# Transformer layer: distance-biased attention, output projection, block-quantized SiLU feed-forward, layer norms

A Trainium2 kernel in raw Bass for eight cores, and a series of changes to it. Each change is traced through the code, then its result is given.

The kernel runs one transformer layer over 2048 tokens of width 1024: attention, an output projection with layer norm, and a gated SiLU feed-forward part whose activations are quantized in blocks of 16. Each instruction is registered through `op`, which gives it a time `at` and, if it signals a semaphore, a token; every engine's list is sorted by `(at, seq)`, and an assert in `op` lets a wait name only an operation that comes earlier in that order. Attention is cut into units of one head pair and 512 queries, 16 steps apart; tensor forms scores and value products, scalar takes exponentials, vector empties `ps_ab`, and `put_norm` sends the softmax sums through DRAM before the final multiply into `attnT`. `job_w` computes 16 row tiles in nine `wrow` buffers, with `w_free` as the token that gives a row back, while `job_g` and `job_d` use `hb`, `hq` and `hqT`, which lie partly over the same bytes as the rows. Semaphore counts behind the tokens are what order engines and DMAs against each other.

## The inputs

The reference program's inputs, by name, type and shape, before any split over the cores:

~~~text
L0_attn_x: float32 [8, 2048, 1024]
L0_attn_Wq: float32 [1024, 1024]
L0_attn_bq: float32 [1024]
L0_attn_Wk: float32 [1024, 1024]
L0_attn_bk: float32 [1024]
L0_attn_Wv: float32 [1024, 1024]
L0_attn_bv: float32 [1024]
L0_attn_Wo: float32 [1024, 1024]
L0_attn_bo: float32 [1024]
L0_attn_alpha: float32 []
L0_ffn_w_gate: float32 [2816, 1024]
L0_ffn_w_up: float32 [2816, 1024]
L0_ffn_w_down: float32 [1024, 2816]
~~~

## The kernel

This version passes the check below. Parts that the changes do not touch are left out, as marked.

~~~python
import numpy as np
import concourse.bass as bass
import concourse.mybir as mybir
from concourse.bass_utils import run_bass_kernel_spmd
from contextlib import ExitStack
F32 = mybir.dt.float32
BF16 = mybir.dt.bfloat16
U16 = mybir.dt.uint16
AF = mybir.ActivationFunctionType
ALU = mybir.AluOpType
AX = mybir.AxisListType
T = 2048
D = 1024
NP = 8
NTT = T // 128
NCT = D // 128
QC = 512
NQC = T // QC
I_FF = 2816
HF = I_FF // 2
NIT = I_FF // 128
EPS = 1e-5
S_MUL = 2.0 ** 63 / 6.0
S_MIN = 1e-12 * 2.0 ** 63
X_MUL = (1.0 - 2.0 ** -24) * 2.0 ** -63
Q_MUL = 2.0 ** 63
class Sem:
    def __init__(self, nc, es, name):
        self.h = es.enter_context(nc.semaphore(name))
        self.n = 0
class Tok:
    def __init__(self, sem, at, seq):
        self.sem = sem
        self.at = at
        self.seq = seq
        self.val = None
class Prog:
    ENGS = ("tensor", "vector", "scalar", "gpsimd", "sync")
    def __init__(self):
        self.ops = {e: [] for e in self.ENGS}
        self.own = {}
        self.seq = 0
    def op(self, eng, at, fn, waits=(), sem=None, k=1, signal=True):
        self.seq += 1
        if sem is None and signal:
            sem = self.own[eng]
        tok = Tok(sem, at, self.seq) if sem is not None else None
        waits = [t for t in waits if t is not None]
        for t in waits:
            assert (t.at, t.seq) < (at, self.seq), (eng, t.at, at)
        self.ops[eng].append((at, self.seq, fn, waits, sem, k, tok))
        return tok
    def finish(self):
        for eng in self.ENGS:
            self.ops[eng].sort(key=lambda o: (o[0], o[1]))
            for (_, _, _, _, sem, k, tok) in self.ops[eng]:
                if sem is not None:
                    sem.n += k
                    tok.val = sem.n
# ... lines 60 to 73 left out
def build_program():
    nc = bass.Bass("TRN2", target_bir_lowering=False)
    dram = lambda n, s, dt=F32, kind="ExternalInput": nc.dram_tensor(n, s, dt, kind=kind).ap()
# ... lines 77 to 101 left out
    with es:
# ... lines 103 to 106 left out
        BASE = 16384
        KB = 1024
        def sb(name, cols, dt, off):
            size = cols * (4 if dt == F32 else 2)
            assert off % 32 == 0 and BASE + off + size <= 229344, (name, off, size)
            return nc.alloc_sbuf_tensor_at(name, [128, cols], dt, offset=BASE + off).ap()
        O_C = 0
        O_X = 17 * KB
        O_AT = O_X + 32 * KB
        O_R1 = O_AT + 32 * KB
        O_R2 = O_R1 + 44 * KB
        O_EV = O_R2 + 48 * KB
        O_QZ = O_EV + 10 * KB
        bqs = sb("bqs", NCT, F32, O_C)
        bq8 = sb("bq8", NCT, F32, O_C + 32)
        bks = sb("bks", NCT, F32, O_C + 64)
        aneg = sb("aneg", 1, F32, O_C + 96)
        nhalf = sb("nhalf", 1, F32, O_C + 128)
        stat = sb("stat", 64, F32, O_C + 384)
        one33 = sb("one33", 128, BF16, O_C + 640)
        bo33 = sb("bo33", D, BF16, O_C + 1 * KB)
        bvb = sb("bvb", D, F32, O_C + 5 * KB)
        tab = sb("tab", 1944, F32, O_C + 9 * KB)
        xT = sb("xTs", NCT * T, BF16, O_X).rearrange("p (q c t) -> p q c t", q=NQC, t=QC)
        attnT = sb("attnT", NP * T, BF16, O_AT).rearrange("p (c t) -> p c t", t=T)
# ... lines 132 to 134 left out
        VW = NTT * 4 * 144
        Vt = [sb("V0", VW, BF16, O_R1 + 16 * KB), sb("V1", VW, BF16, O_R2)]
        VV = [v.rearrange("p (k n d) -> p k n d", n=4, d=144) for v in Vt]
        KT = [sb("KT0", T, BF16, O_R1 + 34 * KB), sb("KT1", T, BF16, O_R2 + 18 * KB)]
        QR = [[sb(f"Q{i}{n}", QC, BF16, o + n * KB) for n in range(4)]
              for i, o in enumerate((O_R2 + 22 * KB, O_R2 + 26 * KB, O_R1 + 38 * KB))]
        PTR = 5
        PT = [sb(f"PT{i}", 2 * QC, BF16, O_R2 + (30 + 2 * i) * KB) for i in range(PTR)]
        SD = [sb(f"SD{i}", 2 * QC, F32, O_R2 + (40 + 4 * i) * KB) for i in range(2)]
        AVs = [[sb(f"AV{h}{i}", QC, F32, O_EV + (4 * i + 2 * h) * KB) for h in range(2)]
               for i in range(2)]
        recD = sb("recD", QC, F32, O_EV + 8 * KB)
        cD = sb("cD", 8, F32, O_C + 192)
        cR = sb("cR", 8, F32, O_C + 224)
        wst = [sb(f"wst{i}", HF, F32, O_QZ + 5632 * i) for i in range(2)]
        wqo = [sb(f"wqo{i}", HF, BF16, O_QZ + 11264 + 2816 * i) for i in range(2)]
        wtr = [sb(f"wtr{i}", HF, BF16, O_QZ + 16896 + 2816 * i) for i in range(2)]
        qr = sb("qr", 88, F32, O_QZ + 22528)
        qs = sb("qs", 88, F32, O_QZ + 22880)
        ring = [sb(f"ring{i}", D, F32, O_X + 4 * KB * i) for i in range(4)]
        wo = sb("wos", NCT * D, BF16, O_X + 16 * KB).rearrange("p (c d) -> p c d", d=D)
        wdT = sb("wdT", NIT * D, BF16, O_X + 20 * KB).rearrange(
            "p (q i d) -> p q i d", i=NIT, d=128)
        wgT = sb("wgT", NIT * D, BF16, O_R1).rearrange("p (n c i) -> p n c i", c=NCT, i=128)
        wuT = sb("wuT", NIT * D, BF16, O_R1 + 44 * KB).rearrange(
            "p (n c i) -> p n c i", c=NCT, i=128)
        O_Z = O_R1 + 88 * KB
# ... lines 162 to 164 left out
        hq = [sb(f"hq{i}", HF, BF16, O_Z + 20992 + 2816 * i) for i in range(2)]
        hqT = [sb(f"hqT{i}", I_FF, BF16, O_Z + 26624 + 5632 * i).rearrange(
            "p (i t) -> p i t", t=128) for i in range(2)]
        wrow = [sb(f"wrow{i}", D, F32, O_QZ + 4 * KB * i) for i in range(5)] + ring
        W_SLOT = [5, 6, 7, 8] + [(0, 1, 2, 3, 4, 5)[k % 6] for k in range(NTT - 4)]
        assert O_QZ == O_Z + 14 * KB
        stat2 = sb("stat2", 64, F32, O_C + 3 * KB)
        sg = [sb(f"sg{i}", QC, F32, O_C + 5 * KB + 2 * KB * i) for i in range(2)]
        x1q = [sb(f"x1q{i}", D, BF16, O_C + 9 * KB + 2 * KB * i) for i in range(2)]
        junk = sb("junk", D, BF16, O_C + 13 * KB)
        fr = sb("fr", 88, F32, O_C + 15 * KB)
        fs = sb("fs", 88, F32, O_C + 15 * KB + 384)
        ps = es.enter_context(nc.psum_tensor("ps", [128, 4096], F32)).ap()
        sc_ps = [ps[:, 1024 * i:1024 * (i + 1)] for i in range(3)]
# ... lines 179 to 182 left out
        TE, DV, AC, PO, SP = "tensor", "vector", "scalar", "gpsimd", "sync"
        op = p.op
        def quant_chain(src, xn, o, F, r, s):
            nb = F // 16
            blk = lambda a: a.rearrange("p (b k) -> p b k", k=16)
            bc = lambda a: a.unsqueeze(2).broadcast_to([128, nb, 16])
            r, s = r[:, 0:nb], s[:, 0:nb]
            hi = xn.bitcast(U16)[:, 1::2]
            u = o.bitcast(U16)
            k = F / 1024.0
            return [
                (1.22 * k, lambda e: e.tensor_reduce(
                    out=r, in_=blk(src), axis=AX.X, op=ALU.max, apply_absolute_value=True)),
                (0.22, lambda e: e.tensor_scalar(
                    out=s, in0=r, scalar1=S_MUL, scalar2=S_MIN, op0=ALU.mult, op1=ALU.max)),
                (0.56 * k, lambda e: e.reciprocal(out=r, in_=s)),
                (1.23 * k, lambda e: e.scalar_tensor_tensor(
                    out=blk(xn), in0=blk(src), scalar=X_MUL, in1=bc(r),
                    op0=ALU.mult, op1=ALU.mult)),
                (0.69 * k, lambda e: e.tensor_scalar(
                    out=u, in0=hi, scalar1=32.0, scalar2=None, op0=ALU.add)),
                (0.43 * k, lambda e: e.tensor_scalar(
                    out=u, in0=u, scalar1=0xFFC0, scalar2=None, op0=ALU.bitwise_and)),
                (1.23 * k, lambda e: e.scalar_tensor_tensor(
                    out=blk(o), in0=blk(o), scalar=Q_MUL, in1=bc(s),
                    op0=ALU.mult, op1=ALU.mult)),
            ]
# ... lines 210 to 213 left out
        def load_x(c, a):
            t_x[c] = op(PO, a, lambda e: e.dma_start(
                out=xT[:, c], in_=xT_h[c].rearrange("p (c t) -> p c t", t=QC)),
                sem=d_x[c], k=16)
        def load_qk(hp, a, free):
            s = hp % 2
            for w, h in ((0, wq_h), (1, wk_h)):
                t_w[hp] = op(PO, a, lambda e, w=w, h=h: e.dma_start(
                    out=wqk[s][w], in_=h[hp].rearrange("p (c m) -> p c m", m=128)),
                    [free], sem=d_w[s], k=16)
        def load_v(g, a, free):
            t_v[g] = op(PO, a, lambda e: e.dma_start(
                out=wvs, in_=wv_h[g].rearrange("p (c m) -> p c m", m=512)),
                [free], sem=d_v, k=16)
# ... lines 228 to 245 left out
                out=bof[r0:r0 + 1, :], in_=bo_h), [t_x[0]], sem=d_o, k=16)
        iota = lambda c0, pat, base, cm: op(
            PO, -97, lambda e: e.iota(out=tab[:, c0[0]:c0[1]], pattern=pat, base=base,
                                      channel_multiplier=cm,
                                      allow_small_or_imprecise_dtypes=True))
        iota((0, 384), [[1, 384]], -128, -1)
        iota((384, 896), [[1, 512]], 0, 0)
        iota((896, 1408), [[-1, 512]], 511, 0)
        iota((1408, 1664), [[-1, 256]], 255, 0)
        iota((1664, 1920), [[1, 256]], 0, 0)
        iota((1920, 1932), [[128, 12]], 128, -1)
        op(PO, -97, lambda e: e.memset(nhalf, -0.5))
        t_i = iota((1932, 1944), [[128, 12]], 1, 1)
        for v in Vt:
            t_one = op(DV, -95.5, lambda e, v=v: e.memset(
                v.rearrange("p (k d) -> p k d", d=72)[:, :, 64:72], 1.0))
        op(DV, -95.5, lambda e: e.memset(one33, 1.0))
        op(DV, -95.5, lambda e: e.tensor_scalar(
            out=bq8, in0=bqs, scalar1=0.125, scalar2=None, op0=ALU.mult), [t_c])
        t1 = op(DV, -95.5, lambda e: e.tensor_scalar(
            out=aneg, in0=aneg, scalar1=-1.0, scalar2=None, op0=ALU.mult), [t_c])
        t2 = op(DV, -95.5, lambda e: e.scalar_tensor_tensor(
            out=tab, in0=tab, scalar=-1.0, in1=tab, op0=ALU.mult, op1=ALU.max), [t_i])
        t3 = op(AC, -95, lambda e: e.activation(
            out=tab, in_=tab, func=AF.Exp, scale=aneg[:, 0:1]), [t1, t2])
        t_tab = op(DV, -94, lambda e: e.tensor_scalar(
            out=tab[:, 384:1920], in0=tab[:, 384:1920], scalar1=0.125, scalar2=None,
            op0=ALU.mult), [t3])
        toep = tab[:, 0:384]
        strB = tab[:, 384:896]
# ... lines 276 to 288 left out
        NU = len(units)
        def at(u, j):
            return 16 * u + j
        steps = {}
        for u, (hp, qc) in enumerate(units):
# ... lines 294 to 297 left out
        BUF = [(j - (j > 7)) % 2 for j in range(16)]
        durs = []
        def dv(a, dur, fn, waits):
            durs.append((a, dur))
            return op(DV, a, fn, waits)
        first_jobs = []
        for c in range(NQC):
# ... lines 305 to 328 left out
        PB, DB = 4, 5
# ... lines 330 to 339 left out
        def put_proj(job, keys, bi=PB):
# ... lines 341 to 398 left out
            if kind == "V" and g == 0 and tt == NTT - 1:
                load_v(1, ke + 0.1, tok)
        def score(u, kt, half, n, q0, q1, out, a, need, signal):
            hp, r0 = units[u][0], 64 * half
            return op(TE, a, lambda e: e.matmul(
                out=out, lhsT=KT[hp % 2][r0:r0 + 64, kt * 128:(kt + 1) * 128],
                rhs=QR[u % 3][n][r0:r0 + 64, q0:q1], start=True, stop=True,
                tile_position=(r0, 0)), need, signal=signal)
# ... lines 407 to 467 left out
        def put_exp(u, j):
            hp, qc = units[u]
            st = steps[u][j]
            exp_put.add((u, j))
            tok, a0 = s_tok[(u, j)]
            k0 = max(ex_last[0] + 0.02, at(u, j) + 1.0, a0 + 0.05)
            ri = pt_n[0] % PTR
            pt_n[0] += 1
            if pt_free[ri] is not None:
                k0 = max(k0, pt_free[ri].at + 0.02)
            ex_last[0] = k0
            need = [tok, pt_free[ri], t_tab]
            if st[0] == "D":
                f = op(AC, k0, lambda e: e.activation(
                    out=PT[ri], in_=SD[j // 8], func=AF.Exp), need)
                sd_exp[j // 8] = f
            else:
# ... lines 485 to 490 left out
                else:
                    for i in range(2):
                        m = 1 - i if j == 3 else i
                        scl = (sclB if j == 3 else sclA)[:, m:m + 1]
                        part = lambda t, i=i: t.rearrange("p (h q) -> p h q", h=2)[
                            :, :, 256 * i:256 * i + 256]
                        f = op(AC, k0, lambda e, scl=scl, part=part: e.activation(
                            out=part(PT[ri]), in_=part(src), func=AF.Exp, scale=scl),
                            need if i == 0 else [], signal=i == 1)
                free_tok[BUF[j]], free_at[BUF[j]] = [f], k0
            g = hp // 4
            first, last = j == 0, j == 15
            need = [f] + [v_tok[(g, k)] for k in st[1:]] + [t_one if u == 0 and first else None]
            ka = max([k0 + (2.6 if first else 0.5), av_at[0] + 0.02]
                     + [t.at + 0.02 for t in need if t is not None])
            if first and u > 0:
                need = need + evac[u - 1]
                ka = max([ka] + [t.at + 0.02 for t in evac[u - 1]])
            if st[0] == "N":
                prods = [(h, st[1], 512 * h, 0, 512) for h in range(2)]
            else:
                q0 = 256 if j in (3, 15) else 0
                prods = [(h, k, 512 * h + 256 * i if st[0] == "F" else 256 * h + 512 * i, q0, 256)
                         for i, k in enumerate(st[1:]) for h in range(2)]
            for i, (h, k, c0, q0, w) in enumerate(prods):
                tok = op(TE, ka, lambda e, h=h, k=k, c0=c0, q0=q0, w=w: e.matmul(
                    out=ps_ab[h][:, q0:q0 + w], lhsT=VV[g][:, k, hp % 4, 8 * h:8 * h + 128],
                    rhs=PT[ri][:, c0:c0 + w], start=first, stop=j > 12,
                    skip_group_check=True), need if i == 0 else [], signal=i == len(prods) - 1)
            av_at[0] = ka
            pt_free[ri] = tok
            av_last[hp] = tok
            if last:
                put_norm(u, ka, tok)
        d_n1 = sem("dN1")
        d_n2 = sem("dN2")
        d_n3 = sem("dN3")
        d_n4 = sem("dN4")
        recip = [None]
        def put_norm(u, ka, av):
            hp, qc = units[u]
            s = u % 2
            ev = []
            for half in range(2):
                ev.append(dv(ka + 0.1 + 0.01 * half, 0.68, lambda e, half=half: e.tensor_copy(
                    out=AVs[s][half], in_=ps_ab[half]), [av, norm.get(u - 2)]))
            evac[u] = ev
            for half, row in enumerate((64, 56)):
                t1 = op(PO, ka + 0.5, lambda e, half=half, row=row: e.dma_start(
                    out=den_d[s:s + 1, half * QC:(half + 1) * QC],
                    in_=AVs[s][half][row:row + 1, :]), ev, sem=d_n1, k=16)
            t2 = op(PO, ka + 0.6, lambda e: e.dma_start(
                out=cD, in_=den_d[s].rearrange("(p j) -> p j", j=8)), [t1, recip[0]],
                sem=d_n2, k=16)
            kr = ka + 8.0 if u < NU - 1 else ka + 19.0
            t3 = dv(kr, 0.15, lambda e: e.reciprocal(out=cR, in_=cD), [t2, rec_st[0]])
            recip[0] = t3
            t4 = op(PO, kr + 0.1, lambda e: e.dma_start(
                out=rec_d[s].rearrange("(p j) -> p j", j=8), in_=cR), [t3], sem=d_n3, k=16)
            rec_st[0] = t4
            for half in range(2):
                t5 = op(PO, kr + 0.2, lambda e, half=half: e.dma_start(
                    out=recD[64 * half:64 * half + 64, :],
                    in_=rec_d[s:s + 1, half * QC:(half + 1) * QC].broadcast_to([64, QC])),
                    [t4, norm.get(u - 1)], sem=d_n4, k=16)
            km = ka + 18.0 if u < NU - 1 else ka + 33.0
            for half in range(2):
                lo = slice(64 * half, 64 * half + 64)
                norm[u] = dv(km + 0.1 * half, 0.68, lambda e, half=half, lo=lo: e.tensor_tensor(
                    out=attnT[lo, hp, qc * QC:(qc + 1) * QC], in0=AVs[s][half][lo, :],
                    in1=recD[lo, :], op=ALU.mult), [t5])
        rec_st = [None]
        for i, job in enumerate(first_jobs):
            put_proj(job, [-48.0 + 2.0 * i] * 8, bi=(4, 5, 0, 1, 2, 3)[i % 6])
        for i in range(2):
            free_tok[i] = bfree[2 * i][0] + bfree[2 * i + 1][0]
            free_at[i] = max(bfree[2 * i][1], bfree[2 * i + 1][1])
        exps = [(u, j) for u in range(NU) for j in range(16)]
        xi = 0
        def drain(cond):
            nonlocal xi
            while cond():
                put_exp(*exps[xi])
                xi += 1
        seq = []
        for u in range(NU):
            for j in range(16):
                if steps[u][j][0] != "D":
                    seq.append((at(u, j) - 0.98, "S", u, j))
            n = len(jobs[u])
            for i, job in enumerate(jobs[u]):
                b_ = at(u, 4 * (i * 4 // n) + 0.6)
                seq.append((b_, "P", job, [b_ + x for x in (0, 0, 0, 1, 1, 1, 2, 2)]))
        seq.sort(key=lambda t: t[0])
        for nominal, kind, a_, b_ in seq:
            if kind == "P":
                put_proj(a_, b_)
            else:
                drain(lambda: free_at[BUF[b_]] > 1e8
                      or a_ > 0 and b_ % 4 == 0 and (a_ - 1, 8 * (b_ // 8) + 7) not in exp_put)
                put_score(a_, b_, nominal)
        drain(lambda: xi < len(exps))
        A_END = ex_last[0] + 4.0
# ... lines 594 to 608 left out
        U_US, P_US = 1.27, 0.95
# ... lines 610 to 635 left out
        def w_load(k, a):
            src, _, F = chunks[k]
            loads[k] = op(SP, a, lambda e: e.dma_start(out=wst[k % 2][:, 0:F], in_=src),
                          [w_read.get(k - 2), t_x[3] if k < 2 else None],
                          sem=d_wl[k % 2], k=16)
# ... lines 641 to 665 left out
        W_DONE = cur + 5.0
# ... lines 667 to 670 left out
        SLOT = 0.222
        gate = t_attn + [prev] + t_ws + [av_last[NP - 1]]
        pe_gate = list(free_tok[0]) + list(free_tok[1])
        started = set()
        def fop(eng, a, fn, waits=(), sem=None, k=1, signal=True):
            waits = list(waits)
            if eng not in started:
                started.add(eng)
                waits += gate if eng == SP else pe_gate
            return op(eng, a, fn, waits, sem=sem, k=k, signal=signal)
        d_wo = sem("dWO")
        t_pj = proj_last["all"]
        t_wo = op(PO, at(30, 9), lambda e: e.dma_start(
            out=wo, in_=wo_h.rearrange("p (c d) -> p c d", d=D)), [t_pj], sem=d_wo, k=16)
        SEG = [(0, 4), (4, 4), (8, 3), (11, 4), (15, 4), (19, 3)]
# ... lines 686 to 714 left out
            def __init__(self, ready, ops, done):
                self.ready = ready
                self.ops = ops
                self.toks = []
                self.done = done
                self.end = None
            def step(self):
                dur, fn, extra = self.ops[len(self.toks)]
                a = max(dve[0], self.ready)
                tk = fop(DV, a, fn, [self.toks[-1] if self.toks else fchain[0]] + extra())
                fchain[0] = tk
                self.toks.append(tk)
                dve[0] = a + dur
                if len(self.toks) == len(self.ops):
                    self.end = dve[0]
                    queue.remove(self)
                    self.done(tk, dve[0])
        def fill(until):
            while queue:
                c = queue[0]
                a = max(dve[0], c.ready)
                if a + c.ops[len(c.toks)][0] * 0.5 > until:
                    return
                c.step()
        def urgent(t, dur, fn, waits):
            fill(t)
            a = max([t, dve[0]] + [w.at + 0.001 for w in waits if w is not None])
            tk = fop(DV, a, fn, waits)
            dve[0] = a + dur
            return tk, a + dur
        def force(c, n):
            while len(c.toks) < n:
                queue[0].step()
        junk_tok = [None]
        ln_n = [0]
        def layer_norm(x, t, tk):
# ... lines 751 to 759 left out
            ts = lambda o, i, m, b_: (lambda e: e.tensor_scalar(
                out=c(o), in0=c(i), scalar1=m, scalar2=b_, op0=ALU.mult, op1=ALU.add))
            tt = lambda o, i, j, f: (lambda e: e.tensor_tensor(
                out=c(o), in0=c(i), in1=j, op=f))
            g1 = fop(PO, t, ts(2, 0, -1.0 / D, 0.0), [a2])
            g2 = fop(PO, t, ts(3, 1, 1.0 / D, EPS), [g1])
            g3 = fop(PO, t, tt(4, 2, c(2), ALU.mult), [g2])
            g4 = fop(PO, t, tt(5, 3, c(4), ALU.subtract), [g3])
            g5 = fop(PO, t, tt(6, 5, nhalf, ALU.pow), [g4])
            g6 = fop(PO, t, tt(7, 2, c(6), ALU.mult), [g5])
            n = fop(AC, t + 2.4, lambda e: e.activation(
                out=x, in_=x, func=AF.Identity, scale=c(6), bias=c(7)), [g6])
            return n, t + 3.7
        ln_w = [0]
        ln_done = [None] * 4
        def layer_norm_w(x, tk):
            o = 16 * (ln_w[0] % 4)
            ln_w[0] += 1
            c = lambda i, j=1: stat2[:, o + i:o + i + j]
            for h in range(2):
                tk, t = urgent(dve[0], 0.6, lambda e, h=h: e.bn_stats(
                    out=c(6 * h, 6), in_=x[:, 512 * h:512 * h + 512]), [tk, ln_done[o // 16]])
            tk, t = urgent(t, 0.1, lambda e: e.bn_aggr(out=c(12, 2), in_=c(0, 12)), [tk])
            tk, t = urgent(t, 0.1, lambda e: e.tensor_scalar(
                out=c(0), in0=c(12), scalar1=-1.0, scalar2=None, op0=ALU.mult), [tk])
            tk, t = urgent(t, 0.1, lambda e: e.tensor_scalar(
                out=c(1), in0=c(13), scalar1=EPS, scalar2=None, op0=ALU.add), [tk])
            tk = fop(PO, t + 0.05, lambda e: e.tensor_tensor(
                out=c(14), in0=c(1), in1=nhalf, op=ALU.pow), [tk])
            tk = fop(PO, t + 0.06, lambda e: e.tensor_tensor(
                out=c(15), in0=c(0), in1=c(14), op=ALU.mult), [tk])
            t += 1.0
            n = fop(AC, t + 0.05, lambda e: e.activation(
                out=x, in_=x, func=AF.Identity, scale=c(14), bias=c(15)), [tk])
            ln_done[o // 16] = n
            return n, t + 1.3
        y_free = [(None, 0.0), (None, 0.0)]
        y_n = [0]
        pe = [X0]
        w_free = {i: None for i in range(9)}
        x1_st = {}
        w_last = [None]
        def job_w(tt):
            s = W_SLOT[tt]
            row = wrow[s]
            if tt < 4:
                a = at(30, 1)
                ld = op(SP, a, lambda e: e.dma_start(out=row, in_=x_r[tt]),
                        [t_pj], sem=d_wl2[s], k=16)
            else:
                a = max(X0 - 8.0, pe[0] - 12.0,
                        w_free[s].at + 0.01 if w_free[s] else 0.0)
                ld = op(SP, a, lambda e: e.dma_start(out=row, in_=x_r[tt]),
                        [w_free[s]] if w_free[s] else [prev] + t_ws, sem=d_wl2[s], k=16)
            y = y_n[0] % 2
            y_n[0] += 1
            t0 = max(pe[0], y_free[y][1] + 0.01, a + 0.1)
            ya = ps_y[y]
            need = [t_wo, y_free[y][0], norm[NU - 4 + tt // 4], t_bo]
            for c in range(2):
                fop(TE, t0, lambda e, c=c: e.matmul(
                    out=ya[:, c * 512:(c + 1) * 512], lhsT=one33[0:33, :],
                    rhs=bo33[0:33, c * 512:(c + 1) * 512], start=True, stop=False),
                    need if c == 0 else [], signal=False)
            for i in range(NCT):
                for c in range(2):
                    last = i == NCT - 1 and c == 1
                    tk = fop(TE, t0, lambda e, i=i, c=c: e.matmul(
                        out=ya[:, c * 512:(c + 1) * 512],
# ... lines 829 to 843 left out
        def take_ring():
            s = ring_n[0] % 3
            ring_n[0] += 1
            old = ring_user[s]
            if old is None:
                return s, w_free[6 + s]
            if isinstance(old, Chain):
                force(old, 5)
                return s, old.toks[4]
            return s, old
        x1_chain = {}
        x1q_tr = {}
        xt_last = {}
        xt_at = {}
        def start_x1(tt, t):
            s, fr_ = take_ring()
            row = ring[1 + s]
            sv, ts = x1_st[tt]
            a = max(t, ts - 2.0, fr_.at + 0.01, sv.at + 0.01)
            ld = fop(SP, a, lambda e: e.dma_start(out=row, in_=x1_r[tt]),
                     [fr_, sv], sem=d_rl[s], k=16)
            q = tt % 2
            if tt >= 2:
                force(x1_chain[tt - 2], 7)
            def done_(tok, t_):
                b_ = max([t_ + 0.05] + ([xt_last[tt - 2].at + 0.01] if tt >= 2 else []))
                x1q_tr[tt] = fop(SP, b_, lambda e: e.dma_start_transpose(
                    out=x1qT[q], in_=x1q[q]), [tok, xt_last.get(tt - 2)],
                    sem=d_xt[q], k=16)
                xt_at[tt] = b_ + 6.0
            ch = quant_chain(row, row, x1q[q], D, fr, fs)
            ex = [lambda: [ld], lambda: [], lambda: [], lambda: [],
                  lambda: [x1q_tr.get(tt - 2)], lambda: [], lambda: []]
            c = Chain(max(a, ts) + 5.0, [(d, f, x) for (d, f), x in zip(ch, ex)], done_)
            queue.append(c)
            x1_chain[tt] = c
            ring_user[s] = c
        HB_WAS = ((), (0,), (0, 1))
        HQ_WAS = ((1, 2), (2,))
        HQT_WAS = ((3, 4), (4,))
        g_n = [0]
        h_n = [0]
        h_chain = [None, None, None]
        silu_tok, mul_tok = {}, {}
        hq_tr = {}
        hq_at = {}
        hcs = {}
        d_last = {}
        def segment(tt, ci, xt):
            n0, nn = SEG[ci]
            n_ = g_n[0]
            g_n[0] += 1
            g = n_ % 2
            F = nn * 128
            half = ci // 3
            c0 = (n0 - 11 * half) * 128
            if ci % 3 == 0:
                h_n[0] += 1
                if h_chain[(h_n[0] - 1) % 3] is not None:
                    force(h_chain[(h_n[0] - 1) % 3], 5)
            hs = (h_n[0] - 1) % 3
            t0 = pe[0]
            for k_, (wT, pst, tw) in enumerate(((wgT, ps_g, t_wg), (wuT, ps_u, t_wu))):
                for i in range(NCT):
                    need = []
                    if i == 0:
                        need = [xt, tw[ci], silu_tok.get(n_ - 2) if k_ == 0
                                else mul_tok.get(n_ - 2)]
                        t0 = max([t0] + [w.at + 0.001 for w in need if w is not None])
                    last = i == NCT - 1
                    tk = fop(TE, t0, lambda e, i=i, wT=wT, pst=pst: e.matmul(
                        out=pst[g][:, 0:F], lhsT=x1qT[tt % 2][:, i, :],
                        rhs=wT[:, n0:n0 + nn, i, :], start=(i == 0),
                        stop=(i == NCT - 1)), need, signal=last)
                if k_ == 0:
                    tg = tk
                t0 += 8 * SLOT * F / 512
            pe[0] = t0
            mo = mul_tok.get(n_ - 2)
            si = fop(AC, max(t0 - 8 * SLOT * F / 512 + 0.05, mo.at + 0.01 if mo else 0),
                     lambda e: e.activation(
                out=sg[g][:, 0:F], in_=ps_g[g][:, 0:F], func=AF.Silu), [tg, mo])
            silu_tok[n_] = si
            ch_ = h_chain[hs]
            old = [ch_.toks[4]] if ch_ is not None else gate + [w_free[i] for i in HB_WAS[hs]]
            mu, t = urgent(t0 + 0.05, 0.68 * F / 512, lambda e: e.tensor_tensor(
                out=hb[hs][:, c0:c0 + F], in0=sg[g][:, 0:F], in1=ps_u[g][:, 0:F],
                op=ALU.mult), [tk, si] + old)
            mul_tok[n_] = mu
            if ci % 3 == 2:
                idx = 2 * tt + half
                q = idx % 2
                def done_(tok, t_):
                    fr_ = d_last.get(tt - 2)
                    b_ = max(t_ + 0.05, fr_.at + 0.01 if fr_ else 0.0)
                    was = [w_free[i] for i in HQT_WAS[tt % 2]] if tt < 2 else []
                    hq_tr[idx] = fop(SP, b_, lambda e: e.dma_start_transpose(
                        out=hqT[tt % 2][:, 11 * half:11 * half + 11, :], in_=hq[q]),
                        [tok, fr_] + was, sem=d_ht[half][tt % 2], k=16)
                    hq_at[idx] = b_ + 8.0
                cc = quant_chain(hb[hs], hb[hs], hq[q], HF, fr, fs)
                ex = [lambda: [mu], lambda: [], lambda: [], lambda: [],
                      lambda: [hq_tr.get(idx - 2)] + (
                          [w_free[i] for i in HQ_WAS[q]] if idx < 2 else []),
                      lambda: [], lambda: []]
                c = Chain(t, [(d, f, x) for (d, f), x in zip(cc, ex)], done_)
                queue.append(c)
                h_chain[hs] = c
                hcs[idx] = c
            return tk
        def job_g(tt):
            force(x1_chain[tt], 7)
            if tt >= 2:
                force(hcs[2 * tt - 3], 7)
            pe[0] = max(pe[0], xt_at[tt])
            for ci in range(6):
                tk = segment(tt, ci, x1q_tr[tt])
            xt_last[tt] = tk
        t_wd = []
        out_last = {}
        def job_d(tt):
            force(hcs[2 * tt + 1], 7)
            pe[0] = max(pe[0], hq_at[2 * tt + 1])
            s, fr_ = take_ring()
            row = ring[1 + s]
            a = max(pe[0] - 6.0, fr_.at + 0.01)
            ld = fop(SP, a, lambda e: e.dma_start(out=row, in_=x1_r[tt]),
                     [fr_, x1_st[tt][0]], sem=d_rl[s], k=16)
            y = y_n[0] % 2
            y_n[0] += 1
            ya = ps_y[y]
            t0 = max(pe[0], y_free[y][1] + 0.01, a + 0.1)
            final = tt == NTT - 1
            order = [(it, c) for it in range(NIT) for c in range(2)]
            if final:
                order = [(it, c) for c in range(2) for it in range(NIT)]
            tks = []
            for it, c in order:
                need = []
                if (it, c) == (0, 0):
                    need = [hq_tr[2 * tt], y_free[y][0]] + t_wd
                elif (it, c) == (NIT // 2, 0):
                    need = [hq_tr[2 * tt + 1]]
                last = it == NIT - 1 and (c == 1 or final)
                tk = fop(TE, t0, lambda e, it=it, c=c: e.matmul(
                    out=ya[:, c * 512:(c + 1) * 512], lhsT=hqT[tt % 2][:, it, :],
                    rhs=wdT[:, 4 * c:4 * c + 4, it, :],
                    start=(it == 0), stop=(it == NIT - 1)), need, signal=last)
                if last:
                    tks.append(tk)
            pe[0] = t0 + 44 * SLOT
            d_last[tt] = tk
            if final:
                last_rows(row, ya, tks, ld, t0)
                return
            rt, t = urgent(pe[0] + 0.05, 1.25, lambda e: e.tensor_tensor(
                out=row, in0=ya, in1=row, op=ALU.add), [tk, ld])
            y_free[y] = (rt, t)
            nt, t = layer_norm(row, t + 0.05, rt)
            sv = fop(PO, t + 0.1, lambda e: e.dma_start(out=out_r[tt], in_=row),
                     [nt], sem=d_rs[s], k=16)
            ring_user[s] = sv
            out_last[s] = sv
        def last_rows(row, ya, tks, ld, t0):
            hv = lambda a, h: a[:, 512 * h:512 * h + 512]
            c = lambda i, j=1: stat2[:, i:i + j]
            st = []
            for h in range(2):
                rt, t = urgent(t0 + 22 * SLOT * (h + 1), 0.63, lambda e, h=h: e.tensor_tensor(
                    out=hv(row, h), in0=hv(ya, h), in1=hv(row, h), op=ALU.add), [tks[h], ld])
                tk, t = urgent(t, 0.75, lambda e, h=h: e.bn_stats(
                    out=c(6 * h, 6), in_=hv(row, h)), [rt])
                st.append(tk)
            tk, t = urgent(t, 0.21, lambda e: e.bn_aggr(out=c(12, 2), in_=c(0, 12)), st)
            tk, t = urgent(t, 0.15, lambda e: e.tensor_scalar(
                out=c(0), in0=c(12), scalar1=-1.0, scalar2=None, op0=ALU.mult), [tk])
            tk, t = urgent(t, 0.15, lambda e: e.tensor_scalar(
                out=c(1), in0=c(13), scalar1=EPS, scalar2=None, op0=ALU.add), [tk])
            tk = fop(PO, t + 0.05, lambda e: e.tensor_tensor(
                out=c(14), in0=c(1), in1=nhalf, op=ALU.pow), [tk])
            tk = fop(PO, t + 0.06, lambda e: e.tensor_tensor(
                out=c(15), in0=c(0), in1=c(14), op=ALU.mult), [tk])
            t += 1.0
            n0 = fop(AC, t + 0.05, lambda e: e.activation(
                out=hv(row, 0), in_=hv(row, 0), func=AF.Identity, scale=c(14), bias=c(15)), [tk])
            n1, _ = urgent(t + 0.05, 0.6, lambda e: e.tensor_scalar(
                out=hv(row, 1), in0=hv(row, 1), scalar1=c(14), scalar2=c(15),
                op0=ALU.mult, op1=ALU.add), [tk])
            for h, n in enumerate((n0, n1)):
                fop((PO, SP)[h], t + 1.0, lambda e, h=h: e.dma_start(
                    out=hv(out_r[NTT - 1], h), in_=hv(row, h)), [n], sem=d_fin[h], k=16)
        for tt in range(NTT):
# ... lines 1036 to 1052 left out
        LAG = 1
# ... lines 1054 to 1060 left out
        END = pe[0] + 100.0
        for r in sorted(out_last):
            op(SP, END, lambda e, r=r: e.wait_ge(d_rs[r].h, d_rs[r].n), [], signal=False)
        for f in d_fin:
            op(SP, END, lambda e, f=f: e.wait_ge(f.h, f.n), [], signal=False)
        p.finish()
        with nc.Block() as block:
            @block.tensor
            def _(e):
                p.emit("tensor", e)
            @block.vector
            def _(e):
                p.emit("vector", e)
            @block.scalar
            def _(e):
                p.emit("scalar", e)
            @block.gpsimd
            def _(e):
                p.emit("gpsimd", e)
            @block.sync
            def _(e):
                p.emit("sync", e)
    return nc
def kernel(L0_attn_x, L0_attn_Wq, L0_attn_bq, L0_attn_Wk, L0_attn_bk,
# ... lines 1085 to 1088 left out
    B = x.shape[0]
    def pairs(w):
        return f32(np.asarray(w).T.reshape(NCT, 128, NP, 128).transpose(2, 1, 0, 3)
                   .reshape(NP, 128, NCT * 128))
    ins = {
# ... lines 1094 to 1100 left out
        "bv_b": f32(np.tile(np.asarray(L0_attn_bv).reshape(1, D), (128, 1))),
        "bo_b": f32(np.asarray(L0_attn_bo).reshape(1, D)),
        "alpha_b": f32(np.tile(np.asarray(L0_attn_alpha).reshape(1, 1), (128, 1))),
# ... lines 1104 to 1113 left out
~~~

## The check

Each version is built for the chip and then run in the instruction-level simulator with its race detector on. The run must end, and the outputs must be finite and agree with the reference within bounds. A version can fail by a data race (a PSUM bank conflict among them), a semaphore race, a deadlock, NaN or inf, wrong values, a read of memory that it has not written, or a refusal by the build. The simulator fills memory that was never written with NaN and refuses most reads of bytes that still belong to an earlier tile.

## Change 1, to the kernel above

~~~diff
--- before.py
+++ after.py
@@ -943,9 +943,7 @@
                     hq_at[idx] = b_ + 8.0
                 cc = quant_chain(hb[hs], hb[hs], hq[q], HF, fr, fs)
                 ex = [lambda: [mu], lambda: [], lambda: [], lambda: [],
-                      lambda: [hq_tr.get(idx - 2)] + (
-                          [w_free[i] for i in HQ_WAS[q]] if idx < 2 else []),
-                      lambda: [], lambda: []]
+                      lambda: [hq_tr.get(idx - 2)], lambda: [], lambda: []]
                 c = Chain(t, [(d, f, x) for (d, f), x in zip(cc, ex)], done_)
                 queue.append(c)
                 h_chain[hs] = c
~~~

The change removes the `HQ_WAS` waits from the fifth operation of the first two `hb` quantization chains, leaving only the wait on `hq_tr`. Two things are to be checked: whether the first write to `hq[0]` is ordered after the last accesses to `wrow[1]` and `wrow[2]`, and whether the first write to `hq[1]` is ordered after the last access to `wrow[2]`.

`hq[0]` starts at `O_Z + 20992`, which is `O_QZ + 6656`, and ends at 9472. `wrow[1]` ends at 8192 and `wrow[2]` begins there, so the buffer covers bytes of both. `W_SLOT` gives row 1 to tiles 5 and 11, and row 2 to tiles 6 and 12. The first write is the fifth operation of chain 0, `out=u`. It waits on the chain's fourth token and on `hq_tr.get(-2)`, which is None. At the chain's head, `mu` waits on `gate` and on `HB_WAS[0]`, which is empty.

The load for tile 11 waited on `w_free[1]` as tile 5 left it, so one store out of row 1 is known to be over. The store of tile 11's row is awaited through `HB_WAS[2]` by `mu` of tile 1, and in `start_x1(11)`, both after the fifth operation of chain 0. Vector can overwrite `wrow[1]` while that DMA reads it.

`hq[1]`, 9472 to 12288, lies in `wrow[2]`. Chain 1 waits through `HB_WAS[1]` on row 0 alone, so tile 12's store is open as well. Chain 0 comes first on vector, so its race is met first.

Verdict: it fails with a data race.

Result: the version failed with a data race.

~~~text
RaceCondition: Single-core race (core 0)
WRITE(hq0_111) without proper synchronization with prior op READ(wrow1_116) that updates dYS1 to 32, but this WRITE only waited on dYS1 >= 16. The prior op is SDMA packets on SWDGE queue 0 (qPoolDynamic) engines 0,1,2,3,4,5,6,7,8,9,10,11,12,13,14,15 (#226 on engine 0).
Prior Instruction I-12238 :  PL DMACopy out=[dt.float32@x1_scr_set+1441792:[[1024, 128], [1, 1024]]] in=[dt.float32@wrow1_116_set:[[1024, 128], [1, 1024]]] queue=qPoolDynamic mode=Copy oob_is_err=True cce_op=AluOpType.bypass single_packet=False ant_dge_precooked=False  update:S[dYS1]+=16
[cut]
~~~

## Change 2, to the kernel above

~~~diff
--- before.py
+++ after.py
@@ -973,29 +973,17 @@
             y_n[0] += 1
             ya = ps_y[y]
             t0 = max(pe[0], y_free[y][1] + 0.01, a + 0.1)
-            final = tt == NTT - 1
-            order = [(it, c) for it in range(NIT) for c in range(2)]
-            if final:
-                order = [(it, c) for c in range(2) for it in range(NIT)]
-            tks = []
-            for it, c in order:
-                need = []
-                if (it, c) == (0, 0):
-                    need = [hq_tr[2 * tt], y_free[y][0]] + t_wd
-                elif (it, c) == (NIT // 2, 0):
-                    need = [hq_tr[2 * tt + 1]]
-                last = it == NIT - 1 and (c == 1 or final)
-                tk = fop(TE, t0, lambda e, it=it, c=c: e.matmul(
-                    out=ya[:, c * 512:(c + 1) * 512], lhsT=hqT[tt % 2][:, it, :],
-                    rhs=wdT[:, 4 * c:4 * c + 4, it, :],
-                    start=(it == 0), stop=(it == NIT - 1)), need, signal=last)
-                if last:
-                    tks.append(tk)
+            for it in range(NIT):
+                for c in range(2):
+                    last = it == NIT - 1 and c == 1
+                    tk = fop(TE, t0, lambda e, it=it, c=c: e.matmul(
+                        out=ya[:, c * 512:(c + 1) * 512], lhsT=hqT[tt % 2][:, it, :],
+                        rhs=wdT[:, 4 * c:4 * c + 4, it, :],
+                        start=(it == 0), stop=(it == NIT - 1)),
+                        [hq_tr[2 * tt], hq_tr[2 * tt + 1], y_free[y][0]] + t_wd
+                        if it == 0 and c == 0 else [], signal=last)
             pe[0] = t0 + 44 * SLOT
             d_last[tt] = tk
-            if final:
-                last_rows(row, ya, tks, ld, t0)
-                return
             rt, t = urgent(pe[0] + 0.05, 1.25, lambda e: e.tensor_tensor(
                 out=row, in0=ya, in1=row, op=ALU.add), [tk, ld])
             y_free[y] = (rt, t)
~~~

The change sends the last tile of `job_d` through the ordinary path instead of `last_rows`, and its first matmul waits for both `hq_tr` transposes. Two things are to be checked: whether the closing waits on `d_fin` can complete with the increments the program now issues, and whether the closing waits on `d_rs` cover the store of `out_r[NTT - 1]`.

The printed increments of `d_fin` come from the two stores in `last_rows`, and its call has gone from `job_d`. `Sem` starts with `n = 0`, and `finish` adds `k` only for registered operations, so `f.n` stays 0. The closing `d_fin` lambdas run in the blocks after `p.finish()`, and each becomes `wait_ge(f.h, 0)`. A semaphore at zero meets that at once, so nothing hangs there.

Tile 15 now runs through `layer_norm` to `sv`, the store of `out_r[tt]`, which waits on `nt` and adds 16 to `d_rs[s]`. `out_last[s] = sv` puts that slot among the keys of the closing loop. The loop waits for `d_rs[r].n`, the sum over all stores with that semaphore, which is reached only when tile 15's store has landed too.

The first matmul waits on both transposes, so every `hqT` read of the tile follows them; before, the second was awaited at `NIT // 2`. `t0` is at least `hq_at[2 * tt + 1]`, 8.0 past the transpose. The transposes wait on `d_last.get(tt - 2)`, not on this tile, so no circle forms.

Verdict: it passes the check.

Result: the version passed the check.

## Change 3, on top of change 2

~~~diff
--- before.py
+++ after.py
@@ -146,6 +146,7 @@
         recD = sb("recD", QC, F32, O_EV + 8 * KB)
         cD = sb("cD", 8, F32, O_C + 192)
         cR = sb("cR", 8, F32, O_C + 224)
+        none8 = sb("none8", 8, F32, O_C + 256)
         wst = [sb(f"wst{i}", HF, F32, O_QZ + 5632 * i) for i in range(2)]
         wqo = [sb(f"wqo{i}", HF, BF16, O_QZ + 11264 + 2816 * i) for i in range(2)]
         wtr = [sb(f"wtr{i}", HF, BF16, O_QZ + 16896 + 2816 * i) for i in range(2)]
@@ -255,6 +256,7 @@
         iota((1664, 1920), [[1, 256]], 0, 0)
         iota((1920, 1932), [[128, 12]], 128, -1)
         op(PO, -97, lambda e: e.memset(nhalf, -0.5))
+        op(PO, -97, lambda e: e.memset(none8, -1.0))
         t_i = iota((1932, 1944), [[128, 12]], 1, 1)
         for v in Vt:
             t_one = op(DV, -95.5, lambda e, v=v: e.memset(
@@ -503,8 +505,9 @@
             need = [f] + [v_tok[(g, k)] for k in st[1:]] + [t_one if u == 0 and first else None]
             ka = max([k0 + (2.6 if first else 0.5), av_at[0] + 0.02]
                      + [t.at + 0.02 for t in need if t is not None])
+            own = [[], []]
             if first and u > 0:
-                need = need + evac[u - 1]
+                own = [[t] for t in evac[u - 1]]
                 ka = max([ka] + [t.at + 0.02 for t in evac[u - 1]])
             if st[0] == "N":
                 prods = [(h, st[1], 512 * h, 0, 512) for h in range(2)]
@@ -516,7 +519,8 @@
                 tok = op(TE, ka, lambda e, h=h, k=k, c0=c0, q0=q0, w=w: e.matmul(
                     out=ps_ab[h][:, q0:q0 + w], lhsT=VV[g][:, k, hp % 4, 8 * h:8 * h + 128],
                     rhs=PT[ri][:, c0:c0 + w], start=first, stop=j > 12,
-                    skip_group_check=True), need if i == 0 else [], signal=i == len(prods) - 1)
+                    skip_group_check=True), (need if i == 0 else []) + (own[h] if i < 2 else []),
+                    signal=i == len(prods) - 1)
             av_at[0] = ka
             pt_free[ri] = tok
             av_last[hp] = tok
@@ -542,18 +546,19 @@
             t2 = op(PO, ka + 0.6, lambda e: e.dma_start(
                 out=cD, in_=den_d[s].rearrange("(p j) -> p j", j=8)), [t1, recip[0]],
                 sem=d_n2, k=16)
-            kr = ka + 8.0 if u < NU - 1 else ka + 19.0
-            t3 = dv(kr, 0.15, lambda e: e.reciprocal(out=cR, in_=cD), [t2, rec_st[0]])
+            kr = ka + 2.1
+            t3 = op(PO, kr, lambda e: e.tensor_tensor(
+                out=cR, in0=cD, in1=none8, op=ALU.pow), [t2, rec_st[0]])
             recip[0] = t3
             t4 = op(PO, kr + 0.1, lambda e: e.dma_start(
                 out=rec_d[s].rearrange("(p j) -> p j", j=8), in_=cR), [t3], sem=d_n3, k=16)
             rec_st[0] = t4
             for half in range(2):
-                t5 = op(PO, kr + 0.2, lambda e, half=half: e.dma_start(
+                t5 = op(PO, kr + (0.2 if u < NU - 1 else 22.0), lambda e, half=half: e.dma_start(
                     out=recD[64 * half:64 * half + 64, :],
                     in_=rec_d[s:s + 1, half * QC:(half + 1) * QC].broadcast_to([64, QC])),
                     [t4, norm.get(u - 1)], sem=d_n4, k=16)
-            km = ka + 18.0 if u < NU - 1 else ka + 33.0
+            km = ka + {NU - 1: 33.0, NU - 2: 38.0}.get(u, 18.0)
             for half in range(2):
                 lo = slice(64 * half, 64 * half + 64)
                 norm[u] = dv(km + 0.1 * half, 0.68, lambda e, half=half, lo=lo: e.tensor_tensor(
@@ -780,15 +785,15 @@
                 tk, t = urgent(dve[0], 0.6, lambda e, h=h: e.bn_stats(
                     out=c(6 * h, 6), in_=x[:, 512 * h:512 * h + 512]), [tk, ln_done[o // 16]])
             tk, t = urgent(t, 0.1, lambda e: e.bn_aggr(out=c(12, 2), in_=c(0, 12)), [tk])
-            tk, t = urgent(t, 0.1, lambda e: e.tensor_scalar(
-                out=c(0), in0=c(12), scalar1=-1.0, scalar2=None, op0=ALU.mult), [tk])
-            tk, t = urgent(t, 0.1, lambda e: e.tensor_scalar(
-                out=c(1), in0=c(13), scalar1=EPS, scalar2=None, op0=ALU.add), [tk])
-            tk = fop(PO, t + 0.05, lambda e: e.tensor_tensor(
+            tk = fop(PO, t + 0.05, lambda e: e.tensor_scalar(
+                out=c(1), in0=c(13), scalar1=1.0, scalar2=EPS, op0=ALU.mult, op1=ALU.add), [tk])
+            tk = fop(PO, t + 0.06, lambda e: e.tensor_tensor(
                 out=c(14), in0=c(1), in1=nhalf, op=ALU.pow), [tk])
-            tk = fop(PO, t + 0.06, lambda e: e.tensor_tensor(
-                out=c(15), in0=c(0), in1=c(14), op=ALU.mult), [tk])
-            t += 1.0
+            tk = fop(PO, t + 0.07, lambda e: e.tensor_tensor(
+                out=c(0), in0=c(12), in1=c(14), op=ALU.mult), [tk])
+            tk = fop(PO, t + 0.08, lambda e: e.tensor_scalar(
+                out=c(15), in0=c(0), scalar1=-1.0, scalar2=0.0, op0=ALU.mult, op1=ALU.add), [tk])
+            t += 1.4
             n = fop(AC, t + 0.05, lambda e: e.activation(
                 out=x, in_=x, func=AF.Identity, scale=c(14), bias=c(15)), [tk])
             ln_done[o // 16] = n
@@ -943,9 +948,7 @@
                     hq_at[idx] = b_ + 8.0
                 cc = quant_chain(hb[hs], hb[hs], hq[q], HF, fr, fs)
                 ex = [lambda: [mu], lambda: [], lambda: [], lambda: [],
-                      lambda: [hq_tr.get(idx - 2)] + (
-                          [w_free[i] for i in HQ_WAS[q]] if idx < 2 else []),
-                      lambda: [], lambda: []]
+                      lambda: [hq_tr.get(idx - 2)], lambda: [], lambda: []]
                 c = Chain(t, [(d, f, x) for (d, f), x in zip(cc, ex)], done_)
                 queue.append(c)
                 h_chain[hs] = c
~~~

The change moves the softmax reciprocal and part of `layer_norm_w` to gpsimd, splits the `evac` wait per half, retimes `put_norm`, and removes the `HQ_WAS` waits. Two things are to be checked: whether every waiter on `norm[NU - 2]` is scheduled after it, and whether the first writes to `hq` are ordered after the last accesses to `wrow[1]` and `wrow[2]`.

`norm[NU - 2]` is registered at `ka + 38.0` and, for the second half, 38.1. The `recD` loads of unit NU - 1 wait on it at `kr + 22.0`, that unit's `ka + 24.1`. Units are 16 apart in `at`, so the loads nominally stand at 40.1 on the same clock. `job_w` names the token for tiles 8 to 11, and `op` asserts the order of each pair, so none can run reversed.

`hq[0]` covers `O_QZ + 6656` to 9472, across `wrow[1]` (4096 to 8192) and `wrow[2]` (8192 to 12288). `W_SLOT` puts tiles 5 and 11 in row 1, tiles 6 and 12 in row 2. The fifth operation of chain 0 now waits only on the chain's fourth token, because `hq_tr.get(-2)` is None. `mu` adds `gate` and `HB_WAS[0]`, which is empty.

Tile 11's load waited on `w_free[1]` from tile 5, which covers one store out of row 1. No wait on this path covers the second, so vector writes `hq[0]` while the DMA may still read `wrow[1]`. `hq[1]` over `wrow[2]` is open too, in the later chain 1.

Verdict: it fails with a data race.

Result: the version failed with a data race.

~~~text
RaceCondition: Single-core race (core 0)
WRITE(hq0_112) without proper synchronization with prior op READ(wrow1_117) that updates dYS1 to 32, but this WRITE only waited on dYS1 >= 16. The prior op is SDMA packets on SWDGE queue 0 (qPoolDynamic) engines 0,1,2,3,4,5,6,7,8,9,10,11,12,13,14,15 (#226 on engine 0).
Prior Instruction I-12248 :  PL DMACopy out=[dt.float32@x1_scr_set+1441792:[[1024, 128], [1, 1024]]] in=[dt.float32@wrow1_117_set:[[1024, 128], [1, 1024]]] queue=qPoolDynamic mode=Copy oob_is_err=True cce_op=AluOpType.bypass single_packet=False ant_dge_precooked=False  update:S[dYS1]+=16
[cut]
~~~
